# First message layer: per-slot message sums interleaved with the one-hot and stationary work on the vector engine

A Trainium2 kernel in raw Bass, reviewed for correctness before it was run.

## The reference

~~~python
import numpy as np
import jax
import jax.numpy as jnp
def _softmax(x, axis=-1):
    return jax.nn.softmax(x, axis=axis)
def _gelu(x):
    return jax.nn.gelu(x, approximate=True)
def _silu(x):
    return jax.nn.silu(x)
def _sigmoid(x):
    return jax.nn.sigmoid(x)
def _layernorm(x, axis=-1, eps=1e-05):
    m = jnp.mean(x, axis=axis, keepdims=True)
    v = jnp.var(x, axis=axis, keepdims=True)
    return (x - m) / jnp.sqrt(v + eps)
def _scatter_add(tgt, idx, src, axis=0):
    return tgt.at[idx].add(src)
def _segment_sum(src, seg, n):
    return jax.ops.segment_sum(src, seg, n)
kernel_name = 'mk_gnn_resnorm_d2_gnn_r16_c14c93'
def setup_inputs(seed: int=0):
    np.random.seed(seed)
    _w = jnp.asarray
    def _rec_inputs():
        import jax
        import jax.numpy as jnp
        _gk = jax.random.key(seed)
        x = -0.0009044 + 1 * jax.random.normal(jax.random.fold_in(_gk, 1), (6250, 16), jnp.float32)
        src = jax.random.randint(jax.random.fold_in(_gk, 2), (200000,), 0, 6250, jnp.int32)
        dst = jnp.minimum((6250 * jax.random.uniform(jax.random.fold_in(_gk, 3), (200000,)) ** 2.0).astype(jnp.int32), 99999)
        _o = jnp.argsort(dst, stable=True)
        src = src[_o]
        dst = dst[_o]
        edge_attr_16 = -3.57403e-05 + 0.999761 * jax.random.normal(jax.random.fold_in(_gk, 12), (200000, 16), jnp.float32)
        edge_attr_8 = -5.3897e-05 + 0.999841 * jax.random.normal(jax.random.fold_in(_gk, 13), (200000, 8), jnp.float32)
        node_vec1 = -0.00472126 + 0.997171 * jax.random.normal(jax.random.fold_in(_gk, 15), (6250, 1), jnp.float32)
        return (x, src, dst, edge_attr_16, edge_attr_8, node_vec1)
    x, src, dst, edge_attr_16, edge_attr_8, node_vec1 = _rec_inputs()
    def _L0_gnn_setup():
        import jax, jax.numpy as jnp
        import numpy as np
        N_NODES = 6250
        N_EDGES = 200000
        D_NODE = 16
        D_EDGE = 8
        D_HIDDEN = 16
        key = jax.random.key(seed)
        ks = jax.random.split(key, 8)
        node_features = jax.random.normal(ks[0], (N_NODES, D_NODE), dtype=jnp.float32)
        edge_attr_e3nn = jax.random.normal(ks[1], (N_EDGES, D_EDGE), dtype=jnp.float32)
        node_attr_scalar_raw = jax.random.normal(ks[2], (N_NODES, 1), dtype=jnp.float32)
        W_msg_tp = jax.random.normal(ks[3], (D_NODE, D_EDGE, D_HIDDEN), dtype=jnp.float32)
        W_msg_lin = jax.random.normal(ks[4], (D_HIDDEN, D_HIDDEN), dtype=jnp.float32)
        W_upd_tp = jax.random.normal(ks[5], (D_NODE, D_HIDDEN, D_HIDDEN), dtype=jnp.float32)
        W_upd_lin = jax.random.normal(ks[6], (D_HIDDEN, D_NODE), dtype=jnp.float32)
        edge_index = jax.random.randint(ks[7], (2, N_EDGES), 0, N_NODES, dtype=jnp.int64)
        return {'node_features': node_features, 'edge_attr_e3nn': edge_attr_e3nn, 'node_attr_scalar_raw': node_attr_scalar_raw, 'W_msg_tp': W_msg_tp, 'W_msg_lin': W_msg_lin, 'W_upd_tp': W_upd_tp, 'W_upd_lin': W_upd_lin, 'edge_index': edge_index}
    _L0_gnn_all = _L0_gnn_setup()
    _L0_gnn_in = {k: v for k, v in _L0_gnn_all.items() if k in ('W_msg_tp', 'W_msg_lin', 'W_upd_tp', 'W_upd_lin')}
    del _L0_gnn_all
    def _L1_gnn_setup():
        import jax, jax.numpy as jnp
        import numpy as np
        N_NODES = 1875
        N_EDGES = 18750
        IN_FEATS = 16
        OUT_FEATS = 16
        EDGE_DIM = 16
        key = jax.random.key(seed)
        ks = jax.random.split(key, 8)
        feat = jax.random.normal(ks[0], (N_NODES, IN_FEATS), dtype=jnp.float32)
        efeat = jax.random.normal(ks[1], (N_EDGES, EDGE_DIM), dtype=jnp.float32)
        W_msg = jax.random.normal(ks[2], (EDGE_DIM, IN_FEATS * OUT_FEATS), dtype=jnp.float32) * 0.1
        b_msg = jnp.zeros((IN_FEATS * OUT_FEATS,), dtype=jnp.float32)
        W_attn = jax.random.normal(ks[3], (EDGE_DIM, IN_FEATS * OUT_FEATS), dtype=jnp.float32) * 0.1
        b_attn = jnp.zeros((IN_FEATS * OUT_FEATS,), dtype=jnp.float32)
        src = jax.random.randint(ks[4], (N_EDGES,), 0, N_NODES, dtype=jnp.int32)
        dst = jax.random.randint(ks[5], (N_EDGES,), 0, N_NODES, dtype=jnp.int32)
        return {'feat': feat, 'efeat': efeat, 'W_msg': W_msg, 'b_msg': b_msg, 'W_attn': W_attn, 'b_attn': b_attn, 'src': src, 'dst': dst}
    _L1_gnn_all = _L1_gnn_setup()
    _L1_gnn_in = {k: v for k, v in _L1_gnn_all.items() if k in ('W_msg', 'b_msg', 'W_attn', 'b_attn')}
    del _L1_gnn_all
    return {'x': x, 'src': src, 'dst': dst, 'edge_attr_16': edge_attr_16, 'edge_attr_8': edge_attr_8, 'node_vec1': node_vec1, 'L0_gnn_W_msg_tp': _L0_gnn_in['W_msg_tp'], 'L0_gnn_W_msg_lin': _L0_gnn_in['W_msg_lin'], 'L0_gnn_W_upd_tp': _L0_gnn_in['W_upd_tp'], 'L0_gnn_W_upd_lin': _L0_gnn_in['W_upd_lin'], 'L1_gnn_W_msg': _L1_gnn_in['W_msg'], 'L1_gnn_b_msg': _L1_gnn_in['b_msg'], 'L1_gnn_W_attn': _L1_gnn_in['W_attn'], 'L1_gnn_b_attn': _L1_gnn_in['b_attn']}
def reference(x, src, dst, edge_attr_16, edge_attr_8, node_vec1, L0_gnn_W_msg_tp, L0_gnn_W_msg_lin, L0_gnn_W_upd_tp, L0_gnn_W_upd_lin, L1_gnn_W_msg, L1_gnn_b_msg, L1_gnn_W_attn, L1_gnn_b_attn):
    import jax
    import jax.numpy as jnp
    def _L0_gnn_ref(node_features, edge_attr_e3nn, node_attr_scalar_raw, W_msg_tp, W_msg_lin, W_upd_tp, W_upd_lin, edge_index):
        import jax, jax.numpy as jnp
        import numpy as np
        N_NODES = 6250
        N_EDGES = 200000
        D_NODE = 16
        D_EDGE = 8
        D_HIDDEN = 16
        n_nodes = node_features.shape[0]
        row = edge_index[0]
        col = edge_index[1]
        norm_msg_tp = 1.0 / np.float32(np.sqrt(D_NODE * D_EDGE))
        norm_upd_tp = 1.0 / np.float32(np.sqrt(D_NODE * D_HIDDEN))
        norm_lin = 1.0 / np.float32(np.sqrt(D_HIDDEN))
        x_j = node_features[col]
        m = jnp.einsum('ei,ej,ijh->eh', x_j, edge_attr_e3nn, W_msg_tp) * norm_msg_tp
        m = jax.nn.silu(m)
        m = m @ W_msg_lin * norm_lin
        agg = jax.ops.segment_sum(m, row, num_segments=n_nodes)
        u = jnp.einsum('ni,nh,ihk->nk', node_features, agg, W_upd_tp) * norm_upd_tp
        u = jax.nn.silu(u)
        u = u @ W_upd_lin * norm_lin
        return node_features + u
    def _L1_gnn_ref(feat, efeat, W_msg, b_msg, W_attn, b_attn, src, dst):
        import jax, jax.numpy as jnp
        import numpy as np
        N_NODES = 1875
        N_EDGES = 18750
        IN_FEATS = 16
        OUT_FEATS = 16
        EDGE_DIM = 16
        N, in_f = feat.shape
        E = efeat.shape[0]
        w_m = (efeat @ W_msg + b_msg).reshape(E, in_f, -1)
        w_a = (efeat @ W_attn + b_attn).reshape(E, in_f, -1)
        h_src = feat[src][:, :, None]
        e1 = w_m * h_src
        e2 = w_a * h_src
        seg_max = jax.ops.segment_max(e2, dst, num_segments=N)
        ex = jnp.exp(e2 - seg_max[dst])
        denom = jax.ops.segment_sum(ex, dst, num_segments=N)
        attn = ex / denom[dst]
        ft = jax.ops.segment_sum(e1 * attn, dst, num_segments=N)
        return ft.sum(axis=1)
    edge_index = jnp.stack([src, dst])
    x = _layernorm(x + _L0_gnn_ref(x, edge_attr_8, node_vec1, L0_gnn_W_msg_tp, L0_gnn_W_msg_lin, L0_gnn_W_upd_tp, L0_gnn_W_upd_lin, edge_index), axis=-1)
    x = _layernorm(x + _L1_gnn_ref(x, edge_attr_16, L1_gnn_W_msg, L1_gnn_b_msg, L1_gnn_W_attn, L1_gnn_b_attn, src, dst), axis=-1)
    return x
_drawn_inputs = setup_inputs
def setup_inputs(seed=0):
    import zlib
    import numpy as np
    out = dict(_drawn_inputs(seed))
    spreads = {'L1_gnn_b_msg': (0.0, 0.1), 'L1_gnn_b_attn': (0.0, 0.1)}
    factors = {}
    for name, (base, spread) in spreads.items():
        noise = np.random.default_rng([zlib.crc32(name.encode()), seed]).standard_normal(out[name].shape)
        drawn = base * np.exp(spread * noise) if base else spread * noise
        out[name] = jnp.asarray(drawn.astype(out[name].dtype))
    for name, factor in factors.items():
        out[name] = (out[name] * factor).astype(out[name].dtype)
    return out
~~~

## The kernel before

This version passed the check below.

Parts that the change does not touch are left out, as marked.

~~~python
from contextlib import ExitStack
import concourse.bass as bass
from concourse import mybir
F32 = mybir.dt.float32
F16 = mybir.dt.float16
BF16 = mybir.dt.bfloat16
I32 = mybir.dt.int32
ALU = mybir.AluOpType
ACT = mybir.ActivationFunctionType
AX = mybir.AxisListType.X
N = 6250
E = 200000
D = 16
DE = 8
P = 125
CH = E // P
J = 8
LANES, HALVES = 128, 2
Q = LANES // HALVES
QE = E // Q
B4 = 4
NBLK = B4 * (-(-QE // (B4 * HALVES * J)))
LE = NBLK * J
SECOND = QE - LE
TWICE = LE - SECOND
OUTSIDE = 1 << 10
assert NBLK % B4 == 0 and SECOND > 0 and J <= TWICE < 2 * J
LO = 8
HI = -(-N // LO)
NB = -(-HI // 128)
NG = NB * LO
NPAD = NB * 128 * LO
HIP = NB * 128
C = D * D
BIG = 1.0e38
SMP = 4
SBL = CH // SMP
PL = 128
TN = -(-N // PL)
RN = 10
NEAR = 3
GP = 128
G4 = 4
NTB = 5
NT = 214
GT = 2 * NT
U = 8
MW = 12
KS = 99
EW = 51
HI3, MID2, LOW1, ONE1 = 0, 3 * D, 5 * D, 6 * D
EMPTY, NEUTRAL = GP * GT, GP * GT + 1
ROWS = GP * GT + 2
SKIP = ROWS
assert GP * GT * G4 >= E + (G4 - 1) * N and J == 2 * G4
EPS = 1e-5
FULL = N // (128 * LO)
REST = (N - FULL * 128 * LO) // LO
LAST = N - FULL * 128 * LO - REST * LO
CUT = 512
SAMPLE_STEP = 3
SEARCHES = (TN + 1) // RN
assert SEARCHES * RN == TN + 1 and PL * TN >= N
KNOWN_STEP = [SAMPLE_STEP + 1 + (n + 1) * (RN + 2) for n in range(SEARCHES)]
BLOCK_STEP = KNOWN_STEP[-1]
TOTAL_STEP = BLOCK_STEP + TN + 1 + 7
PAY_STEP = TOTAL_STEP + 6
FILL_STEP = PAY_STEP + 5
OVER_STEP = FILL_STEP + 2
KEY_STEP = OVER_STEP + 1 + 4 + 4 + 1 + 2 + 2
GROUP_STEPS = KEY_STEP + 6
def gnn(nc, x, src, dst, ea16, ea8, node_vec1, Wmt, Wml, Wut, Wul, Wm, bm, Wa, ba, out):
    ctx = ExitStack()
    with ctx:
        def sb(name, shape, dt=F32):
            return ctx.enter_context(nc.sbuf_tensor(name, shape, dt))
        def sem(name):
            return ctx.enter_context(nc.semaphore(name))
        btab = nc.dram_tensor("btab", (NPAD, DE * D), F32, kind="Internal").ap()
        x1tab = nc.dram_tensor("x1tab", (NPAD, D), F32, kind="Internal").ap()
        smax = nc.dram_tensor("smax", (ROWS, C), F32, kind="Internal").ap()
        ssum = nc.dram_tensor("ssum", (ROWS, 2 * C), F32, kind="Internal").ap()
        lasttab = nc.dram_tensor("lasttab", (NPAD,), I32, kind="Internal").ap()
        meta0 = nc.dram_tensor("meta0", (LANES, NBLK, 4 * J), I32, kind="Internal").ap()
        etab = nc.dram_tensor("etab", (G4 + E + G4, EW), I32, kind="Internal").ap()
        meta1 = nc.dram_tensor("meta1", (GP, NT, MW), I32, kind="Internal").ap()
        gtab = nc.dram_tensor("gtab", (GP * GT, 4), F32, kind="Internal").ap()
# ... lines 88 to 96 left out
        stat = sb("stat", [128, 3, NG])
        w0 = sb("w0", [128, DE * D])
        wu = sb("wu", [128, C])
        wlin = sb("wlin", [128, 128])
# ... lines 101 to 127 left out
        def gsb(name, shape, dt=F32):
            return groups.enter_context(nc.sbuf_tensor(name, shape, dt))
# ... lines 130 to 146 left out
        pg = groups.enter_context(nc.psum_tensor("pg", [128, 2, CUT], F32))
# ... lines 148 to 155 left out
        with ExitStack() as st:
            def tsb(name, shape, dt=F32):
                return st.enter_context(nc.sbuf_tensor(name, shape, dt))
            srci = tsb("srci", [LANES, LE], I32)
            dsti = tsb("dsti", [LANES, LE], I32)
            smpi = tsb("smpi", [P, SMP], I32)
            m0 = tsb("m0", [LANES, NBLK, 4 * J], I32)
            smp = tsb("smp", [P, SMP])
            smpd = tsb("smpd", [P, P, SMP])
# ... lines 165 to 186 left out
            w99_in = sem("w99_in")
            bst = tsb("bst", [128, 2, LO, DE * D])
            pt = st.enter_context(nc.psum_tensor("pt", [128, 2, CUT], F32))
            pb = st.enter_context(nc.psum_tensor("pb", [128, 2, 2, CUT], F32))
# ... lines 191 to 407 left out
        with ExitStack() as st:
            def tsb(name, shape, dt=F32):
                return st.enter_context(nc.sbuf_tensor(name, shape, dt))
            mt = tsb("mt", [LANES, B4, 4, J], I32)
            hilo = tsb("hilo", [LANES, 2, 2, J])
            e8 = tsb("e8", [LANES, B4, J, DE])
            e16 = tsb("e16", [LANES, B4, J, D])
            joined = tsb("joined", [LANES, B4, J, EW], I32)
            rest = tsb("rest", [LANES, 2, J, D])
            bg = tsb("bg", [LANES, B4, J, DE * D])
            msg = tsb("msg", [LANES, 2, J, D])
            sact = tsb("sact", [LANES, 2, J, D])
            s1 = tsb("s1", [LANES, 2, J, D], BF16)
# ... lines 421 to 428 left out
            ohx = tsb("ohx", [LANES, 2, J, LO, D], BF16)
            pagg = st.enter_context(nc.psum_tensor("pagg", [128, 2, CUT], F32))
            loaded = [sem(f"l0_loaded{h}") for h in range(B4)]
            gathered = [sem(f"l0_gathered{h}") for h in range(B4)]
            features_in = [sem(f"l0_features_in{h}") for h in range(B4)]
            src_kept = sem("l0_src_kept")
            ones_made = sem("l0_ones_made")
            high_split = sem("l0_high_split")
            rest_split = sem("l0_rest_split")
            mid_split = sem("l0_mid_split")
            low_split = sem("l0_low_split")
            join_out = [sem(f"l0_join_out{h}") for h in range(B4)]
            z_done = sem("l0_z_done")
            msg_done = sem("l0_msg_done")
            hilo_done = sem("l0_hilo_done")
            act_done = sem("l0_act_done")
            res_done = sem("l0_res_done")
            s2_done = sem("l0_s2_done")
            s3_done = sem("l0_s3_done")
            ohl_done = sem("l0_ohl_done")
            ohx_done = sem("l0_ohx_done")
            rows_made = sem("rows_made")
            stt_done = sem("l0_stt_done")
            ohh_done = sem("l0_ohh_done")
            used = sem("l0_used")
            zeroed = sem("l0_zeroed")
            summed = sem("l0_summed")
            agg_copied = sem("agg_copied")
            block = st.enter_context(nc.Block())
            def split(h, lo, hi):
                return joined[:, h, :, 0:EW - 1].bitcast(BF16)[:, :, lo:hi]
            @block.sync
            def _(sp):
                def load(k, h):
                    sp.dma_start(mt[:, h, :, :].rearrange("p a j -> p (a j)"),
                                 meta0.rearrange("p b c -> p (b c)")[:, bass.ds(k * 4 * J, 4 * J)]).then_inc(loaded[h], 16)
                    for half, at in enumerate((0, SECOND)):
                        sp.dma_start(e8[half * Q:(half + 1) * Q, h, :, :].rearrange("p j c -> p (j c)"),
                                     ea8.rearrange("(q e) c -> q (e c)", q=Q)[:, bass.ds(k * J * DE + at * DE, J * DE)]).then_inc(loaded[h], 16)
                def load_features(k, h):
                    for half, at in enumerate((0, SECOND)):
                        sp.dma_start(e16[half * Q:(half + 1) * Q, h, :, :].rearrange("p j c -> p (j c)"),
                                     ea16.rearrange("(q e) c -> q (e c)", q=Q)[:, bass.ds(k * J * D + at * D, J * D)]).then_inc(features_in[h], 16)
                def features_after(k, h):
                    sp.wait_ge(rest_split, k + 1)
                    sp.nop(nofuse=True)
                    load_features(k + 2, h)
                def store(k, h):
                    sp.wait_ge(low_split, k + 1)
                    sp.nop(nofuse=True)
                    rows = etab[G4:G4 + E, :].rearrange("(q e) c -> q (e c)", q=Q)
                    late = max(TWICE - k * J, 0) if isinstance(k, int) else 0
                    if late < J:
                        parts = ((0, Q, 0, 0), (Q, LANES, late, SECOND))
                    else:
                        parts = ((0, Q // 2, 0, 0), (Q // 2, Q, 0, 0))
                    for lo, hi, first, at in parts:
                        sp.dma_start(rows[lo % Q:lo % Q + hi - lo, bass.ds((k * J + first + at) * EW, (J - first) * EW)],
                                     joined[lo:hi, h, first:J, :].rearrange("p j c -> p (j c)")).then_inc(join_out[h], 16)
                def loads_after(k, h):
                    sp.wait_ge(z_done, k + 1)
                    sp.nop(nofuse=True)
                    sp.wait_ge(hilo_done, k + 1)
                    sp.nop(nofuse=True)
                    sp.wait_ge(src_kept, k + 1)
                    sp.nop(nofuse=True)
                    load(k + B4, h)
                def features_after(k, h):
                    sp.wait_ge(rest_split, k + 1)
                    sp.nop(nofuse=True)
                    load_features(k + B4, h)
                def step(k, h, more=True):
                    if more:
                        loads_after(k, h)
                    if not isinstance(k, int) or k > 0:
                        if not isinstance(k, int) or k - 1 < NBLK - B4:
                            features_after(k - 1, (h - 1) % B4)
                        store(k - 1, (h - 1) % B4)
                for h in range(B4):
                    load(h, h)
                    load_features(h, h)
                sp.wait_ge(gtab_out, 16 * TN)
                sp.dma_start(gt[:, :, :].rearrange("p t c -> p (t c)"),
                             gtab.rearrange("(p t) c -> p (t c)", p=GP)).then_inc(gtab_in, 16)
                sp.wait_ge(rows_made, 4)
                for r in range(2):
                    sp.dma_start(smax[EMPTY + r:EMPTY + r + 1, :], fixed[:, r, 0:C]).then_inc(table_cleared, 16)
                    sp.dma_start(ssum[EMPTY + r:EMPTY + r + 1, :], fixed[:, r, C:3 * C]).then_inc(table_cleared, 16)
                sp.wait_ge(g_step, GROUP_STEPS)
                sp.dma_start(meta1, m1[:, :, :]).then_inc(meta_out, 16)
                sp.wait_ge(zeroed, 1)
                for at in (0, G4 + E):
                    sp.dma_start(etab[at:at + G4, :].rearrange("(a e) c -> a (e c)", a=1),
                                 zb[0:1, :].bitcast(I32)[:, 0:G4 * EW]).then_inc(table_cleared, 16)
                for k in range(B4):
                    step(k, k)
                with sp.Fori(1, NBLK // B4 - 1) as t:
                    for h in range(B4):
                        step(B4 * t + h, h)
                for k in range(NBLK - B4, NBLK + 1):
                    step(k, k % B4, more=False)
                for h in range(B4):
                    sp.wait_ge(join_out[h], 32 * (NBLK // B4 + 1))
                sp.wait_ge(table_cleared, 96)
                sp.wait_ge(meta_out, 32)
            @block.gpsimd
            def _(g):
                def gather(k, h, t):
                    g.wait_ge(loaded[h], 48 * (t + 1))
                    if not isinstance(t, int):
                        g.wait_ge(msg_done, k - B4 + 1)
                    g.nop(nofuse=True)
                    for i in range(J):
                        g.indirect_dma_start(bg[:, h, i, :], None, btab,
                                             bass.IndirectOffsetOnAxis(ap=mt[:, h, 0, i:i + 1], axis=0)).then_inc(gathered[h], 16)
                g.memset(fixed[:, :, :], 0.0).then_inc(rows_made, 1)
                g.wait_ge(rows_made, 1)
                g.memset(fixed[:, 0, C:3 * C].rearrange("p (i a o) -> p i a o", i=D, a=2)[:, :, 0, :], 1.0).then_inc(rows_made, 1)
                g.memset(fixed[:, 1, 0:C], -BIG).then_inc(rows_made, 1)
                g.memset(fixed[:, 0, 0:C], 0.0).then_inc(rows_made, 1)
                for h in range(B4):
                    gather(h, h, 0)
                with g.Fori(1, NBLK // B4) as t:
                    for h in range(B4):
                        gather(B4 * t + h, h, t)
            @block.vector
            def _(v):
                v.memset(zb[:, :], 0.0).then_inc(zeroed, 1)
                for h in range(B4):
                    v.memset(split(h, ONE1, 2 * (EW - 1)), 1.0).then_inc(ones_made, 1)
                v.sem_inc(used, 2)
                def group_words():
                    v.wait_ge(gtab_in, 16)
                    for f in range(4):
                        note(v.tensor_tensor_scan(fill[:, f, :], gt[:, :, f], gt[:, :, f], -1.0, ALU.max, ALU.max))
                    v.wait_ge(g_step, count[0])
                    link(v, v.tensor_copy(prep[:, :], fill[:, :, GT - 1]))
                    assert count[0] == FILL_STEP
                    v.wait_ge(g_pe, 3)
                    link(v, v.tensor_copy(pre[:, 0, :], pg[0:4, 0, 0:128]))
                    v.memset(pre[:, 1, 0:1], -1.0)
                    link(v, v.tensor_tensor_scan(pre[:, 1, 1:128], pre[:, 0, 0:127], pre[:, 0, 0:127], -1.0, ALU.max, ALU.max))
                    assert count[0] == OVER_STEP
                    v.wait_ge(g_pe, 4)
                    link(v, v.tensor_copy(base[:, :], pg[:, 1, 0:4]))
                    for f in range(4):
                        note(v.tensor_scalar(fill[:, f, :], fill[:, f, :], base[:, f:f + 1], None, ALU.max))
                    v.wait_ge(g_step, count[0])
                    begin, nd, end, gfirst = (fill[:, i, :] for i in range(4))
                    aa, lowest, d1, d2 = (ta[:, i, :] for i in range(4))
                    mask = lambda lo, n: m1[:, :, lo:lo + n].bitcast(F32)
                    link(v, v.tensor_tensor(aa, grp[:, :], gfirst, ALU.subtract))
                    link(v, v.scalar_tensor_tensor(out=aa, in0=aa, scalar=float(G4), in1=begin, op0=ALU.mult, op1=ALU.add))
                    by_pair = lambda t: t.rearrange("p (t g) -> p t g", g=2)
                    link(v, v.tensor_scalar(by_pair(lowest)[:, :, 1], by_pair(aa)[:, :, 1], float(E), None, ALU.min))
                    v.tensor_copy(m1[:, :, 0], by_pair(lowest)[:, :, 1])
                    link(v, v.tensor_scalar(by_pair(lowest)[:, :, 0], by_pair(lowest)[:, :, 1], -float(G4), None, ALU.add))
                    v.tensor_tensor(d1, aa, lowest, ALU.subtract)
                    link(v, v.tensor_tensor(d2, end, lowest, ALU.subtract))
                    slot = iota_lo[:, 0:G4].unsqueeze(1).to_broadcast([GP, GT, G4])
                    v.tensor_tensor(va[:, :, :], slot, d1.unsqueeze(2).to_broadcast([GP, GT, G4]), ALU.is_ge)
                    link(v, v.tensor_tensor(vb[:, :, :], slot, d2.unsqueeze(2).to_broadcast([GP, GT, G4]), ALU.is_lt))
                    link(v, v.tensor_tensor(va[:, :, :], va[:, :, :], vb[:, :, :], ALU.mult))
                    v.tensor_scalar(mask(4, J), va[:, :, :].rearrange("p (t g) j -> p t (g j)", g=2), 3 * BIG, -3 * BIG, ALU.mult, ALU.add)
                    v.memset(tb[:, 0:1], 1.0)
                    link(v, v.tensor_tensor(tb[:, 1:GT], nd[:, 1:GT], nd[:, 0:GT - 1], ALU.not_equal))
                    pairs = tb[:, :].rearrange("p (t g) -> p t g", g=2)
                    v.tensor_scalar(mask(1, 2), pairs, -BIG, None, ALU.mult)
                    v.tensor_scalar(mask(3, 1)[:, :, 0], pairs[:, :, 1], -1.0, 1.0, ALU.mult, ALU.add)
                    v.tensor_copy(ends[:, 0:1], nd[:, 0:1])
                    v.tensor_copy(ends[:, 1:2], nd[:, GT - 1:GT])
                    v.tensor_scalar(ends[:, 4:5], nd[:, 0:1], 1.0, None, ALU.add)
                    link(v, v.tensor_scalar(d1, nd, nd[:, 0:1], None, ALU.is_equal))
                    assert count[0] == KEY_STEP
                    v.tensor_tensor(ends[:, 6:7], ends[:, 0:1], ends[:, 1:2], ALU.is_equal)
                    link(v, v.tensor_reduce(ends[:, 3:4], d1, AX, ALU.add))
                    link(v, v.tensor_scalar(ends[:, 3:4], ends[:, 3:4], iota_p[:, 0:1], -1.0, ALU.add, ALU.add))
                    v.tensor_scalar(ends[:, 5:6], ends[:, 3:4], -1.0, float(NEUTRAL), ALU.mult, ALU.add)
                    link(v, v.tensor_scalar(iota_p[:, 1:2], iota_p[:, 0:1], float(GT - 1), None, ALU.add))
                    link(v, v.scalar_tensor_tensor(out=ends[:, 5:6], in0=ends[:, 5:6], scalar=ends[:, 6:7], in1=ends[:, 3:4],
                                                op0=ALU.mult, op1=ALU.add))
                    link(v, v.tensor_copy(hrow[:, :], ends[:, 5:6]))
                    v.wait_ge(g_pe, 5)
                    link(v, v.tensor_scalar(ends[:, 2:3], pg[:, 0, 0:1], -1.0, None, ALU.add))
                    assert count[0] == GROUP_STEPS, count[0]
                def rest_of(k, c):
                    v.wait_ge(high_split, k + 1)
                    v.tensor_tensor(rest[:, c % 2, :, :], e16[:, c, :, :], split(c, HI3, HI3 + D), ALU.subtract).then_inc(rest_split, 1)
                def lowest_of(k, c):
                    v.wait_ge(mid_split, k + 1)
                    v.tensor_tensor(split(c, LOW1, LOW1 + D), rest[:, c % 2, :, :], split(c, MID2, MID2 + D), ALU.subtract).then_inc(low_split, 1)
                def messages(k, c, t):
                    h = c % 2
                    v.wait_ge(gathered[c], 16 * J * (t + 1))
                    z = bg[:, c, :, :].rearrange("p s (j h) -> p s j h", j=DE)
                    v.tensor_tensor(z, z, e8[:, c, :, :].unsqueeze(3).to_broadcast([LANES, J, DE, D]), ALU.mult).then_inc(z_done, 1)
                    v.wait_ge(z_done, k + 1)
                    v.tensor_copy(hilo[:, h, :, :], mt[:, c, 1:3, :]).then_inc(hilo_done, 1)
                    v.tensor_reduce(msg[:, h, :, :], bg[:, c, :, :].rearrange("p s (j h) -> p s h j", j=DE), AX,
                                    ALU.add).then_inc(msg_done, 1)
                    v.wait_ge(hilo_done, k + 1)
                    v.tensor_tensor(ohl[:, h, :, :], iota_lo[0:LANES, :].unsqueeze(1).to_broadcast([LANES, J, LO]),
                                    hilo[:, h, 1, :].unsqueeze(2).to_broadcast([LANES, J, LO]), ALU.is_equal).then_inc(ohl_done, 1)
                def stationaries(k, c):
                    h = c % 2
                    v.wait_ge(used, k + 1)
                    v.wait_ge(act_done, 2 * k + 2)
                    v.tensor_tensor(res[:, h, :, :], sact[:, h, :, :], s1[:, h, :, :], ALU.subtract).then_inc(res_done, 1)
                    rest_of(k, c)
                    for i in range(J):
                        v.tensor_scalar(ohh[:, h, i, :], iota_hi[0:LANES, :], hilo[:, h, 0, i:i + 1], None,
                                        ALU.is_equal).then_inc(ohh_done, 1)
                        if i == 0:
                            v.wait_ge(res_done, k + 1)
                            v.tensor_copy(s2[:, h, :, :], res[:, h, :, :]).then_inc(s2_done, 1)
                        if i == 2:
                            v.wait_ge(s2_done, k + 1)
                            v.tensor_tensor(s3[:, h, :, :], res[:, h, :, :], s2[:, h, :, :], ALU.subtract).then_inc(s3_done, 1)
                            lowest_of(k, c)
                        if i == 1:
                            v.wait_ge(ohx_done, k + 1)
                        if i in (3, 4, 5):
                            part = (s1, s2, s3)[i - 3]
                            if i == 5:
                                v.wait_ge(s3_done, k + 1)
                            v.tensor_tensor(stt[:, h, i - 3, :, :, :],
                                            part[:, h, :, :].unsqueeze(2).to_broadcast([LANES, J, LO, D]),
                                            ohx[:, h, :, :, :],
                                            ALU.mult).then_inc(stt_done, 1)
                group_words()
                messages(0, 0, 0)
                with v.Fori(0, NBLK // B4 - 1) as t:
                    for h in range(B4):
                        messages(B4 * t + h + 1, (h + 1) % B4, t + (h + 1) // B4)
                        stationaries(B4 * t + h, h)
                for k in range(NBLK - B4, NBLK):
                    if k + 1 < NBLK:
                        messages(k + 1, (k + 1) % B4, (k + 1) // B4)
                    stationaries(k, k % B4)
                v.memset(aggt[:, HI:HIP], 0.0)
                v.wait_ge(summed, 1)
                v.tensor_copy(aggt[:, 0:CUT], pagg[:, 0, :]).then_inc(agg_copied, 1)
                v.tensor_copy(aggt[:, CUT:HI], pagg[:, 1, 0:HI - CUT]).then_inc(agg_copied, 1)
            @block.scalar
            def _(act):
                for h in range(B4):
                    act.sem_inc(join_out[h], 32)
                act.wait_ge(ones_made, B4)
                def middle(k, c):
                    act.wait_ge(rest_split, k + 1)
                    act.copy(split(c, MID2, LOW1).rearrange("p j (a c) -> p j a c", a=2),
                             rest[:, c % 2, :, :].unsqueeze(2).to_broadcast([LANES, J, 2, D])).then_inc(mid_split, 1)
                def one_tile(k, c, t):
                    h = c % 2
                    act.wait_ge(join_out[c], 32 * (t + 1))
                    act.wait_ge(loaded[c], 48 * (t + 1))
                    act.copy(joined[:, c, :, EW - 1], mt[:, c, 3, :]).then_inc(src_kept, 1)
                    act.wait_ge(features_in[c], 32 * (t + 1))
                    act.copy(split(c, HI3, MID2).rearrange("p j (a c) -> p j a c", a=3),
                             e16[:, c, :, :].unsqueeze(2).to_broadcast([LANES, J, 3, D])).then_inc(high_split, 1)
                    act.wait_ge(ohl_done, k + 1)
                    act.copy(ohx[:, h, :, :, :], ohl[:, h, :, :].unsqueeze(3).to_broadcast([LANES, J, LO, D])).then_inc(ohx_done, 1)
                    act.wait_ge(msg_done, k + 1)
                    act.activation(sact[:, h, :, :], msg[:, h, :, :], ACT.Silu, scale=float((D * DE) ** -0.5)).then_inc(act_done, 1)
                    act.activation(s1[:, h, :, :], msg[:, h, :, :], ACT.Silu, scale=float((D * DE) ** -0.5)).then_inc(act_done, 1)
                    middle(k, c)
                with act.Fori(0, NBLK // B4) as t:
                    for c in range(B4):
                        one_tile(B4 * t + c, c, t)
            @block.tensor
            def _(pe):
                pe.wait_ge(zeroed, 1)
                pe.matmul(pagg[:, 0, :], zb[:, 0:128], zb[:, :], start=True, stop=False, skip_group_check=True)
                pe.matmul(pagg[:, 1, 0:HI - CUT], zb[:, 0:128], zb[:, 0:HI - CUT], start=True, stop=False, skip_group_check=True)
                pe.wait_ge(g_step, FILL_STEP)
                pe.transpose(pg[0:4, 0, 0:128], prep[:, :], ident[:, :]).then_inc(g_pe, 1)
                pe.wait_ge(g_step, OVER_STEP)
                pe.transpose(pg[:, 1, 0:4], pre[:, 1, :], ident[0:4, 0:4]).then_inc(g_pe, 1)
                pe.wait_ge(g_step, KEY_STEP)
                pe.matmul(pg[:, 0, 0:1], shift[:, :], ends[:, 4:5], start=True, stop=True).then_inc(g_pe, 1)
                with pe.Fori(0, NBLK // B4) as t:
                    for c in range(B4):
                        k, h = B4 * t + c, c % 2
                        pe.wait_ge(stt_done, 3 * k + 3)
                        pe.wait_ge(ohh_done, J * k + J)
                        for i in range(J):
                            for a in range(3):
                                w = stt[:, h, a, i, :, :].rearrange("p l c -> p (l c)")
                                pe.matmul(pagg[:, 0, :], w, ohh[:, h, i, 0:CUT], start=False, stop=False, skip_group_check=True)
                                ins = pe.matmul(pagg[:, 1, 0:HI - CUT], w, ohh[:, h, i, CUT:HI], start=False, stop=False,
                                                skip_group_check=True)
                        ins.then_inc(used, 1)
                pe.matmul(pagg[:, 0, :], zb[:, 0:128], zb[:, :], start=False, stop=True, skip_group_check=True)
                pe.matmul(pagg[:, 1, 0:HI - CUT], zb[:, 0:128], zb[:, 0:HI - CUT], start=False, stop=True,
                          skip_group_check=True).then_inc(summed, 1)
        groups.close()
        def layer_norm(v, step, base):
            a = lambda t: t[:, :, :, :].rearrange("p b l c -> p (b l) c")
            v.tensor_reduce(stat[:, 0, :], a(y), AX, ALU.add).then_inc(step, 1)
            v.wait_ge(step, base + 1)
            v.tensor_scalar(stat[:, 1, :], stat[:, 0, :], 1.0 / D, None, ALU.mult).then_inc(step, 1)
            v.wait_ge(step, base + 2)
            v.tensor_tensor(a(yc), a(y), stat[:, 1, :].unsqueeze(2).to_broadcast([128, NG, D]), ALU.subtract).then_inc(step, 1)
            v.wait_ge(step, base + 3)
            v.tensor_tensor(a(y), a(yc), a(yc), ALU.mult).then_inc(step, 1)
            v.wait_ge(step, base + 4)
            v.tensor_reduce(stat[:, 0, :], a(y), AX, ALU.add).then_inc(step, 1)
            v.wait_ge(step, base + 5)
            v.tensor_scalar(stat[:, 1, :], stat[:, 0, :], 1.0 / D, EPS, ALU.mult, ALU.add).then_inc(step, 1)
            return base + 6
        def layer_norm_end(v, step, base, root):
            a = lambda t: t[:, :, :, :].rearrange("p b l c -> p (b l) c")
            v.wait_ge(root, 1)
            v.reciprocal(stat[:, 0, :], stat[:, 2, :]).then_inc(step, 1)
            v.wait_ge(step, base + 1)
            v.tensor_tensor(a(y), a(yc), stat[:, 0, :].unsqueeze(2).to_broadcast([128, NG, D]), ALU.mult).then_inc(step, 1)
            return base + 2
        with ExitStack() as st:
            def tsb(name, shape, dt=F32):
                return st.enter_context(nc.sbuf_tensor(name, shape, dt))
            agg = tsb("agg", [128, NB, LO, D])
            prod = tsb("prod", [128, 2, 2, D, D])
            u = tsb("u", [128, NB, LO, D])
            us = tsb("us", [128, NB, LO, D])
            ut = tsb("ut", [128, NB, 128])
            pa = st.enter_context(nc.psum_tensor("pa", [128, 2, CUT], F32))
            pc = st.enter_context(nc.psum_tensor("pc", [128, 2, CUT], F32))
            pu = st.enter_context(nc.psum_tensor("pu", [128, 2, CUT], F32))
            pv = st.enter_context(nc.psum_tensor("pv", [128, 2, CUT], F32))
            agg_made = sem("agg_made")
            agg_in = sem("agg_in")
            c_made = sem("c_made")
            prod_done = sem("prod_done")
            u_done = sem("u_done")
            us_done = sem("us_done")
            ut_made = sem("ut_made")
            ut_copied = sem("ut_copied")
            v_made = sem("v_made")
            n_step = sem("l0_norm_step")
            n_root = sem("l0_norm_root")
            block = st.enter_context(nc.Block())
            def bank(t, b):
                return t[:, b // 4, (b % 4) * 128:(b % 4) * 128 + 128]
            @block.tensor
            def _(pe):
                for b in range(NB):
                    ins = pe.matmul(bank(pa, b), aggt[:, b * 128:(b + 1) * 128], wlin[:, :], start=True, stop=True)
                ins.then_inc(agg_made, 1)
                for s in range(NG // 2):
                    if s >= 2:
                        pe.wait_ge(prod_done, s - 1)
                    for r in range(2):
                        ins = pe.matmul(pc[:, s % 2, r * C:(r + 1) * C], xt[:, 2 * s + r, :], wu[0:D, :], start=True, stop=True)
                    ins.then_inc(c_made, 1)
                pe.wait_ge(us_done, 1)
                for b in range(NB):
                    ins = pe.transpose(bank(pu, b), us[:, b, :, :].rearrange("p l c -> p (l c)"), ident[:, :])
                ins.then_inc(ut_made, 1)
                pe.wait_ge(ut_copied, 1)
                for b in range(NB):
                    ins = pe.matmul(bank(pv, b), ut[:, b, :], wul[:, :], start=True, stop=True)
                ins.then_inc(v_made, 1)
            @block.vector
            def _(v):
                flat = lambda t: t[:, :, :, :].rearrange("p b l c -> p (b l c)")
                n = NB * 128
                psum_flat = lambda t: t[:, :, :].rearrange("p a c -> p (a c)")[:, 0:n]
                v.wait_ge(agg_made, 1)
                v.tensor_scalar(flat(agg), psum_flat(pa), D ** -0.5, None, ALU.mult).then_inc(agg_in, 1)
                v.wait_ge(agg_in, 1)
                ag = agg[:, :, :, :].rearrange("p b l c -> p (b l) c")
                uu = u[:, :, :, :].rearrange("p b l c -> p (b l) c")
                for s in range(NG // 2):
# ... lines 802 to 807 left out
                    v.wait_ge(prod_done, s + 1)
                    v.tensor_reduce(uu[:, 2 * s:2 * s + 2, :], prod[:, s % 2, :, :, :].rearrange("p r h k -> p r k h"), AX,
                                    ALU.add).then_inc(u_done, 1)
                v.tensor_scalar(flat(yc), flat(xa), 2.0, None, ALU.mult).then_inc(n_step, 1)
# ... lines 812 to 832 left out
        with ExitStack() as st:
            def tsb(name, shape, dt=F32):
                return st.enter_context(nc.sbuf_tensor(name, shape, dt))
# ... lines 836 to 844 left out
            pt = st.enter_context(nc.psum_tensor("pt1", [128, 2, J, 128], BF16))
            pw = st.enter_context(nc.psum_tensor("pw", [128, 4, CUT], F32))
            ps = st.enter_context(nc.psum_tensor("ps", [128, 2, CUT], F32))
# ... lines 848 to 872 left out
            H = J // 2
            MS = 5
            FIRST_NEG, SECOND_NEG, KEEP, MASKS = 1, 2, 3, 4
# ... lines 876 to 1120 left out
        with ExitStack() as st:
            def tsb(name, shape, dt=F32):
                return st.enter_context(nc.sbuf_tensor(name, shape, dt))
# ... lines 1124 to 1146 left out
            pm = st.enter_context(nc.psum_tensor("pm", [128, 5, 4, 128], F32))
# ... lines 1148 to 1154 left out
            LAST_STEP = 22
# ... lines 1156 to 1169 left out
            FS = 7
# ... lines 1171 to 1236 left out
            def _(v):
# ... lines 1238 to 1294 left out
                def merged_features():
# ... lines 1296 to 1303 left out
                    v.wait_ge(m_step, 3)
                    v.tensor_reduce(mft[:, :, :], t.rearrange("p s i o -> p s o i"), AX, ALU.add).then_inc(m_step, 1)
                    v.wait_ge(xm_in, 32)
                    v.wait_ge(m_step, 4)
                    v.tensor_tensor(ym[:, :, :], xm[:, :, :], mft[:, :, :], ALU.subtract).then_inc(m_step, 1)
                    v.wait_ge(m_step, 5)
                    v.tensor_reduce(mstat[:, 0, :], ym[:, :, :], AX, ALU.add).then_inc(m_step, 1)
                    v.wait_ge(m_step, 6)
                    v.tensor_scalar(mstat[:, 1, :], mstat[:, 0, :], 1.0 / D, None, ALU.mult).then_inc(m_step, 1)
# ... lines 1313 to 1316 left out
                    v.wait_ge(m_step, 9)
                    v.tensor_reduce(mstat[:, 0, :], ym[:, :, :], AX, ALU.add).then_inc(m_step, 1)
                    v.wait_ge(m_step, 10)
                    v.tensor_scalar(mstat[:, 1, :], mstat[:, 0, :], 1.0 / D, EPS, ALU.mult, ALU.add).then_inc(m_step, 1)
# ... lines 1321 to 1389 left out
_INS = ['x', 'src', 'dst', 'edge_attr_16', 'edge_attr_8', 'node_vec1', 'L0_gnn_W_msg_tp', 'L0_gnn_W_msg_lin',
        'L0_gnn_W_upd_tp', 'L0_gnn_W_upd_lin', 'L1_gnn_W_msg', 'L1_gnn_b_msg', 'L1_gnn_W_attn', 'L1_gnn_b_attn']
_OUTS = [((N, D), 'float32')]
def kernel(**inputs):
# ... lines 1394 to 1399 left out
    for name in _INS:
        a = _np.ascontiguousarray(inputs[name])
        arrays[f"in_{name}_dram"] = a
        args.append(nc.dram_tensor(f"in_{name}_dram", a.shape, _mybir.dt.from_np(a.dtype), kind="ExternalInput").ap())
    for i, (shape, dtype) in enumerate(_OUTS):
        dt = _mybir.dt.from_np(_np.dtype(dtype))
        args.append(nc.dram_tensor(f"out_{i}_dram", shape, dt, kind="ExternalOutput").ap())
# ... lines 1407 to 1410 left out
~~~

## The change

The vector engine used to reduce all eight message slots of a block in one `tensor_reduce` inside `messages`, before the previous block's stationaries. The change splits that reduction into eight per-slot reductions in a new `message_sum` and issues one after each step of `stationaries`, so that they fill the gaps between dependent instructions. `msg_done` now counts J per block, and the gather and the activation waits are scaled by J. The wait on `z_done` moves to the first per-slot reduction, its consumer.

~~~diff
--- before.py
+++ after.py
@@ -535,9 +535,9 @@
             def _(g):
                 def gather(k, h, t):
                     g.wait_ge(loaded[h], 48 * (t + 1))
                     if not isinstance(t, int):
-                        g.wait_ge(msg_done, k - B4 + 1)
+                        g.wait_ge(msg_done, J * (k - B4 + 1))
                     g.nop(nofuse=True)
                     for i in range(J):
                         g.indirect_dma_start(bg[:, h, i, :], None, btab,
                                              bass.IndirectOffsetOnAxis(ap=mt[:, h, 0, i:i + 1], axis=0)).then_inc(gathered[h], 16)
@@ -621,16 +621,18 @@
                     h = c % 2
                     v.wait_ge(gathered[c], 16 * J * (t + 1))
                     z = bg[:, c, :, :].rearrange("p s (j h) -> p s j h", j=DE)
                     v.tensor_tensor(z, z, e8[:, c, :, :].unsqueeze(3).to_broadcast([LANES, J, DE, D]), ALU.mult).then_inc(z_done, 1)
-                    v.wait_ge(z_done, k + 1)
                     v.tensor_copy(hilo[:, h, :, :], mt[:, c, 1:3, :]).then_inc(hilo_done, 1)
-                    v.tensor_reduce(msg[:, h, :, :], bg[:, c, :, :].rearrange("p s (j h) -> p s h j", j=DE), AX,
-                                    ALU.add).then_inc(msg_done, 1)
                     v.wait_ge(hilo_done, k + 1)
                     v.tensor_tensor(ohl[:, h, :, :], iota_lo[0:LANES, :].unsqueeze(1).to_broadcast([LANES, J, LO]),
                                     hilo[:, h, 1, :].unsqueeze(2).to_broadcast([LANES, J, LO]), ALU.is_equal).then_inc(ohl_done, 1)
-                def stationaries(k, c):
+                def message_sum(k, c, i):
+                    if i == 0:
+                        v.wait_ge(z_done, k + 1)
+                    v.tensor_reduce(msg[:, c % 2, i, :], bg[:, c, i, :].rearrange("p (j h) -> p h j", j=DE), AX,
+                                    ALU.add).then_inc(msg_done, 1)
+                def stationaries(k, c, following=True):
                     h = c % 2
                     v.wait_ge(used, k + 1)
                     v.wait_ge(act_done, 2 * k + 2)
                     v.tensor_tensor(res[:, h, :, :], sact[:, h, :, :], s1[:, h, :, :], ALU.subtract).then_inc(res_done, 1)
@@ -654,18 +656,22 @@
                             v.tensor_tensor(stt[:, h, i - 3, :, :, :],
                                             part[:, h, :, :].unsqueeze(2).to_broadcast([LANES, J, LO, D]),
                                             ohx[:, h, :, :, :],
                                             ALU.mult).then_inc(stt_done, 1)
+                        if following:
+                            message_sum(k + 1, (c + 1) % B4, i)
                 group_words()
                 messages(0, 0, 0)
+                for i in range(J):
+                    message_sum(0, 0, i)
                 with v.Fori(0, NBLK // B4 - 1) as t:
                     for h in range(B4):
                         messages(B4 * t + h + 1, (h + 1) % B4, t + (h + 1) // B4)
                         stationaries(B4 * t + h, h)
                 for k in range(NBLK - B4, NBLK):
                     if k + 1 < NBLK:
                         messages(k + 1, (k + 1) % B4, (k + 1) // B4)
-                    stationaries(k, k % B4)
+                    stationaries(k, k % B4, following=k + 1 < NBLK)
                 v.memset(aggt[:, HI:HIP], 0.0)
                 v.wait_ge(summed, 1)
                 v.tensor_copy(aggt[:, 0:CUT], pagg[:, 0, :]).then_inc(agg_copied, 1)
                 v.tensor_copy(aggt[:, CUT:HI], pagg[:, 1, 0:HI - CUT]).then_inc(agg_copied, 1)
@@ -687,9 +693,9 @@
                     act.copy(split(c, HI3, MID2).rearrange("p j (a c) -> p j a c", a=3),
                              e16[:, c, :, :].unsqueeze(2).to_broadcast([LANES, J, 3, D])).then_inc(high_split, 1)
                     act.wait_ge(ohl_done, k + 1)
                     act.copy(ohx[:, h, :, :, :], ohl[:, h, :, :].unsqueeze(3).to_broadcast([LANES, J, LO, D])).then_inc(ohx_done, 1)
-                    act.wait_ge(msg_done, k + 1)
+                    act.wait_ge(msg_done, J * (k + 1))
                     act.activation(sact[:, h, :, :], msg[:, h, :, :], ACT.Silu, scale=float((D * DE) ** -0.5)).then_inc(act_done, 1)
                     act.activation(s1[:, h, :, :], msg[:, h, :, :], ACT.Silu, scale=float((D * DE) ** -0.5)).then_inc(act_done, 1)
                     middle(k, c)
                 with act.Fori(0, NBLK // B4) as t:
~~~

## The check

The check is the build for the chip, then a run in the instruction-level simulator with its race detector on. The run must end, and the outputs must be finite and agree with the reference within bounds. The ways it can end:

A. it passes
B. a data race: two accesses to the same memory (SBUF, PSUM or DRAM) that nothing orders, a PSUM bank conflict among them
C. a semaphore race: a wait that different increments can meet, or an increment or clear that is not ordered with a wait and can change what the wait sees
D. deadlock or hang: instructions wait on each other for ever, whether the build finds the cycle, the simulator stops, or the run times out
E. NaN or inf turns up in an output or on the way
F. wrong values: finite, but they differ from the reference by more than the check allows
G. a read of memory that was never written or still holds another tile's data, or an access out of bounds
H. the build refuses the kernel: no space, an operand or instruction that the hardware rules do not allow, or a check of the builder such as low-precision accumulation
I. the chip stops the program with an error

## The review, before the run

**Counts.** QE = 3125 and NBLK = 4·ceil(3125/64) = 196.
- Sums for tile 0 come before the loop. The Fori (t = 0..47) issues sums for 1..192, and the tail issues 193..195 because `following=k + 1 < NBLK` drops the last.
- That gives 196·8 = 1568 increments of `msg_done`, all from one in-order engine. `ohh_done` already reaches 1568.
- The waits `J * (k + 1)` on ScalarE and `J * (k - B4 + 1)` on GpSimd mean "all eight slots of that tile". At k = 4 the gather waits for 8, which is tile 0 complete.

**`bg`.** The in-place multiply is ordered before the sums by `v.wait_ge(z_done, k + 1)` at i == 0. Called with k+1, it waits for k+2, the increment of `messages(k+1)`. Gather k overwrites the buffer only after all sums of k-4. Safe.

**`msg`.** Sums for k+1 write half (k+1)%2, last read by the activations of k-1. `stationaries(k-1)` waited for `act_done` 2(k-1)+2. Safe.

**`sact`, `s1`, `ohx`.** ScalarE rewrites them after `ohl_done` or `msg_done` of tile k. Those come from vector instructions after all of `stationaries(k-2)`, whose reads are therefore finished. Safe.

**`mt`, `e8`.** SP still waits for `z_done`, `hilo_done` and `src_kept` before reloading. Safe.

**Deadlock.** `stationaries(k)` needs `act_done` of k, which needs the sums of k, issued in `stationaries(k-1)` or before the loop. ScalarE's `middle(k)` waits for `rest_split`, issued after the `act_done` wait. No cycle. PE's counts are unchanged.

**Shapes and numerics.** Each reduction maps [128, 16, 8] to [128, 16], with the same sums over j. No new PSUM access and no unwritten read.

**`hilo`: the least trusted place.** The old order was multiply, `v.wait_ge(z_done, k + 1)`, then `v.tensor_copy(hilo[:, h, :, :], mt[:, c, 1:3, :])`. That wait did two jobs. It ordered the reduction after the multiply, and it held the `hilo` overwrite until the vector engine had finished everything issued before the multiply.

The new code drops it before the copy. `hilo` has two halves, and `messages(k+2)` directly follows `stationaries(k)`, so the copy for k+2 overwrites the half that the `ohh` instructions of tile k read as `hilo[:, h, 0, i:i+1]`.

What the vector engine has waited for by then, taking k = 0 and the copy in `messages(2)`:
- `s2_done` covers `ohh` i = 0.
- `s3_done`, waited at i = 5, covers `ohh` up to i = 2, since s3 is issued in i = 2.
- `mid_split` leads back only to `rest_of`, before `ohh` i = 0.
- `z_done` in `message_sum(1, 1, 0)` belongs to the multiply of tile 1, older still.
- `gathered[2]` at t = 0 comes from a gather with no vector dependency. Later gathers only wait for the sums of four tiles earlier.
- `used` proving PE consumed tile 0's `ohh` is waited for only in `stationaries(2)`, after the copy.

So `ohh` reads i = 3..7 have no completed-and-waited event before the overwrite. This is write-after-read on one engine. Only FIFO issue separates them, with a few instructions between.

The Trainium skill's VectorE page reports read-after-write on this engine as unsafe without a semaphore; it reports no measurement for write-after-read. In-order streaming would probably give right values.

The question is whether the detector accepts issue order. Off the tensor engine the visible old code never relies on it: `prod` has two halves though multiply and reduce alternate on one engine, and the GpSimd memsets over `fixed` wait on `rows_made` between overlapping writes. If the detector requires a wait, it reports `hilo` on the first pass through `messages(2)`. Keeping a `z_done` wait before the copy would close it.

Chances: A 0.40, B 0.52, C 0.02, D 0.02, E 0.005, F 0.015, G 0.005, H 0.01, I 0.005.

Forecast: B

## The result

The version failed with a data race.

~~~text
RaceCondition: Single-core race (core 0)
WRITE(hilo) without proper synchronization with prior op READ(hilo) which is DVE instruction #226, but this WRITE is only synchronized with DVE instructions through #223.
Prior Instruction I-1757 : DVE TensorScalarPtr out=[dt.bfloat16@ohh_set+2346:[[12512, 128], [1, 782]]] in=[dt.float16@iota_hi_set:[[782, 128], [1, 782]], dt.float32@hilo_set+3:[[32, 128], [1, 1]]] op0=AluOpType.is_equal reverse0=False op1=AluOpType.bypass reverse1=False apply_transpose=False is_tensor_scalar_addr=False is_scalar_tensor_tensor=False is_tensor_tensor_scan=False negate_second_output=False  update:S[l0_ohh_done]++1
Current Instruction I-1773 : DVE TensorCopy out=[dt.float32@hilo_set:[[32, 128], [1, 16]]] in=[dt.int32@mt_set+72:[[128, 128], [1, 16]]]  update:S[l0_hilo_done]++1
~~~

## The repair

A later version passed the same check. Against the failing version:

~~~diff
--- before.py
+++ after.py
@@ -616,25 +616,24 @@
                     v.tensor_tensor(rest[:, c % 2, :, :], e16[:, c, :, :], split(c, HI3, HI3 + D), ALU.subtract).then_inc(rest_split, 1)
                 def lowest_of(k, c):
                     v.wait_ge(mid_split, k + 1)
                     v.tensor_tensor(split(c, LOW1, LOW1 + D), rest[:, c % 2, :, :], split(c, MID2, MID2 + D), ALU.subtract).then_inc(low_split, 1)
                 def messages(k, c, t):
                     h = c % 2
                     v.wait_ge(gathered[c], 16 * J * (t + 1))
                     z = bg[:, c, :, :].rearrange("p s (j h) -> p s j h", j=DE)
                     v.tensor_tensor(z, z, e8[:, c, :, :].unsqueeze(3).to_broadcast([LANES, J, DE, D]), ALU.mult).then_inc(z_done, 1)
+                    v.wait_ge(z_done, k + 1)
                     v.tensor_copy(hilo[:, h, :, :], mt[:, c, 1:3, :]).then_inc(hilo_done, 1)
                     v.wait_ge(hilo_done, k + 1)
                     v.tensor_tensor(ohl[:, h, :, :], iota_lo[0:LANES, :].unsqueeze(1).to_broadcast([LANES, J, LO]),
                                     hilo[:, h, 1, :].unsqueeze(2).to_broadcast([LANES, J, LO]), ALU.is_equal).then_inc(ohl_done, 1)
                 def message_sum(k, c, i):
-                    if i == 0:
-                        v.wait_ge(z_done, k + 1)
                     v.tensor_reduce(msg[:, c % 2, i, :], bg[:, c, i, :].rearrange("p (j h) -> p h j", j=DE), AX,
                                     ALU.add).then_inc(msg_done, 1)
                 def stationaries(k, c, following=True):
                     h = c % 2
                     v.wait_ge(used, k + 1)
                     v.wait_ge(act_done, 2 * k + 2)
                     v.tensor_tensor(res[:, h, :, :], sact[:, h, :, :], s1[:, h, :, :], ALU.subtract).then_inc(res_done, 1)
                     rest_of(k, c)
                     for i in range(J):
~~~

## Which parts matter

Each of these was run through the same check:

- only the part of the repair at lines 625 to 625 (from `v.tensor_copy(hilo[:, h, :, :], mt[:, c, 1:3, :]).then_inc(hilo_done, `) of the failing version: passed the check
- only the part of the repair at lines 630 to 631 (from `if i == 0:`) of the failing version: failed with a data race, as before

## Why

The fault is a write-after-read on `hilo`, with both accesses on the vector engine. The change removed `v.wait_ge(z_done, k + 1)` from in front of `v.tensor_copy(hilo[:, h, :, :], mt[:, c, 1:3, :]).then_inc(hilo_done, 1)` and put it at the head of `message_sum`.

The tool's operands identify both sides.
- The read is `hilo_set+3` with output `ohh_set+2346`. HI is 782 and 3·782 = 2346, so it is the `ohh` instruction at i = 3 in half 0.
- The write goes to `hilo_set` at offset 0, which is also half 0. Its source is `mt_set+72`. A buffer of `mt` takes 4·8 = 32 words and field 1 starts at 8, so 72 = 2·32 + 8 and c = 2.
- `messages` with c = 2 directly follows `stationaries` with c = 0, and `h = c % 2` gives both the same half.

The phrase "through #223" follows from code order. At i = 2 the code issues the `ohh`, then s3, then the subtraction of `lowest_of`, then the per-slot sum; the `ohh` of i = 3 comes next. If that one is #226, the sum is #225, the subtraction #224 and s3 #223.

The last useful wait before the copy is `v.wait_ge(s3_done, k + 1)` at i == 5. It proves that everything up to s3 has finished. After it, only `gathered[c]` is waited for, and that gather depends on no vector instruction newer than the sums of four tiles earlier. The `ohh` reads of i = 3 to 7 are therefore unproven when the copy overwrites `hilo`.

The spacing agrees. After the read, the copy is the fourteenth vector instruction. Two waits, on `s3_done` and on `gathered`, bring the count to 16, which is 1773 − 1757. These counts are inferred from the code. The message does not name the loop trip, and the same gap exists on every pass.

In the version before the change the wait stood between the multiply and the copy. The multiply is issued after all `ohh` instructions of the tile two back. Its completion on an in-order engine therefore covered their reads.

The part of the repair that matters is the added `v.wait_ge(z_done, k + 1)` before the copy; run alone, it passed. It gives a real order and does not merely silence the checker, because the copy cannot start until the reads have finished.

Removing `if i == 0:` and its wait from `message_sum` has nothing to do with the fault; run alone, that removal still failed with a data race. That wait is redundant. In the same tile's `messages`, `v.wait_ge(hilo_done, k + 1)` follows a copy issued after the multiply, so the multiply is already covered before the first sum.

Splitting the reduction and scaling the `msg_done` waits by J are also not at fault, since the passing version keeps both.

The evidence does not settle whether the unordered overwrite ever changed a value in the simulator.

## On a chip

Nothing shown proves harm on a chip. The VectorE page of the Trainium skill measures stale read-after-write on this engine without a semaphore but reports no write-after-read case. The same page describes a pipe flush after each instruction, though it adds that a next instruction that is not held starts earlier. The engine's queue is in order with at least two instructions (a sum and the multiply) between the last `ohh` read and the copy, so the values would probably be right; that is an inference, not run.

## The review in hindsight

The review forecast B and named the right buffer and the right lines. The deciding step was the observation that the moved wait "did two jobs", followed by tracing what the waits before the copy cover; the list leaves out `res_done` and `ohx_done`, which prove nothing newer. Its line that `s3_done` covers "`ohh` up to i = 2" matches the tool's "through #223", and its proposed `z_done` wait before the copy is the part of the repair that passed alone.

One flaw lies in the support for how strict the detector is. The waits on `rows_made` concern GpSimd, not the vector engine. By themselves they do not settle how the detector treats the vector engine's queue. The two halves of `prod` could equally serve overlap, and part of that loop is left out. So the probability that the check passes, 0.40, was set on weak grounds, although the forecast itself was right.

## What to carry to other kernels

When a wait is moved or deleted, list everything it ordered, not only the producer and consumer named by its semaphore. If a compute instruction of an in-order engine raises that semaphore on completion, the wait also proves that the compute instructions this engine issued before that one have finished (not the DMAs it issued), and a buffer overwrite may rest on that alone. For a buffer with two halves, find the newest completed-and-waited instruction before each overwrite and compare it with the last read of that half. The race detector in this run did not accept issue order on the vector engine in place of a wait.
